# A change to a kernel

A Trainium2 kernel in raw Bass. Each change is traced through the code before it is run; then its result is given, and at the end why.

## The inputs

From the reference program:

~~~python
kernel_name = 'mk_xattn_seq_d1_seqx_r2_ba63a2'
_drawn_inputs = setup_inputs
def setup_inputs(seed: int=0):
    np.random.seed(seed)
    _w = jnp.asarray
    def _rec_inputs():
        import jax
        import jax.numpy as jnp
        _rk = jax.random.key(seed)
        x = -0.0003929 + 0.9999 * jax.random.normal(jax.random.fold_in(_rk, 1), (16, 512, 512), jnp.float32)
        _lenS = 512 - jax.random.randint(jax.random.fold_in(_rk, 7), (16,), 0, max(1, 512 // 4) + 1, jnp.int32)
        _lenS2 = 77 - jax.random.randint(jax.random.fold_in(_rk, 8), (16,), 0, max(1, 77 // 4) + 1, jnp.int32)
        _ctx_1024P = jax.random.normal(jax.random.fold_in(_rk, 11), (16, 16, 512), jnp.float32)
        _ctx_1024c = jax.random.dirichlet(jax.random.fold_in(_rk, 511), 0.3 * jnp.ones((16,), jnp.float32), (16, 77))
        _ctx_1024t = jnp.einsum('bsk,bkd->bsd', _ctx_1024c, _ctx_1024P)
        _ctx_1024t = _ctx_1024t * jax.lax.rsqrt(jnp.mean(jnp.square(_ctx_1024t)) + 1e-12) * 0.953939
        ctx_1024 = 2.81802e-05 + 1.00001 * (_ctx_1024t + 0.3 * jax.random.normal(jax.random.fold_in(_rk, 611), (16, 77, 512), jnp.float32))
        _validS = jnp.arange(512)[None, :] < _lenS[:, None]
        _validS2 = jnp.arange(77)[None, :] < _lenS2[:, None]
        _causal = jnp.tril(jnp.ones((512, 512), dtype=bool))
        mask_BxS_ff1 = jnp.where(jnp.ones((16, 512), dtype=bool), 1.0, 0.0).astype(jnp.float32)
        return (x, ctx_1024, mask_BxS_ff1)
    x, ctx_1024, mask_BxS_ff1 = _rec_inputs()
    def _L0_xattn_setup():
        import jax, jax.numpy as jnp
        import numpy as np
        B, L, D = (8, 1024, 512)
        key = jax.random.key(seed)
        ks = jax.random.split(key, 12)
        s = 1.0 / np.sqrt(D)
        return {'q': jax.random.normal(ks[0], (B, L, D), jnp.float32), 'k': jax.random.normal(ks[1], (B, L, D), jnp.float32), 'v': jax.random.normal(ks[2], (B, L, D), jnp.float32), 'mask': jnp.ones((B, L), jnp.float32), 'Wq': jax.random.normal(ks[3], (D, D), jnp.float32) * s, 'bq': jnp.zeros((D,), jnp.float32), 'Wk': jax.random.normal(ks[4], (D, D), jnp.float32) * s, 'bk': jnp.zeros((D,), jnp.float32), 'Wv': jax.random.normal(ks[5], (D, D), jnp.float32) * s, 'bv': jnp.zeros((D,), jnp.float32), 'Wg': jax.random.normal(ks[6], (2 * D, D), jnp.float32) * (1.0 / np.sqrt(2 * D)), 'bg': jnp.zeros((D,), jnp.float32)}
    _L0_xattn_all = _L0_xattn_setup()
    _L0_xattn_in = {k: v for k, v in _L0_xattn_all.items() if k in ('Wq', 'bq', 'Wk', 'bk', 'Wv', 'bv', 'Wg', 'bg')}
    del _L0_xattn_all
    return {'x': x, 'ctx_1024': ctx_1024, 'mask_BxS_ff1': mask_BxS_ff1, 'L0_xattn_Wq': _L0_xattn_in['Wq'], 'L0_xattn_bq': _L0_xattn_in['bq'], 'L0_xattn_Wk': _L0_xattn_in['Wk'], 'L0_xattn_bk': _L0_xattn_in['bk'], 'L0_xattn_Wv': _L0_xattn_in['Wv'], 'L0_xattn_bv': _L0_xattn_in['bv'], 'L0_xattn_Wg': _L0_xattn_in['Wg'], 'L0_xattn_bg': _L0_xattn_in['bg']}
def setup_inputs(seed=0):
    import zlib
    import numpy as np
    out = dict(_drawn_inputs(seed))
    spreads = {'L0_xattn_bq': (0.0, 0.551),
     'L0_xattn_bk': (0.0, 0.8),
     'L0_xattn_bv': (0.0, 0.1),
     'L0_xattn_bg': (0.0, 0.654)}
    factors = {}
    for name, (base, spread) in spreads.items():
        noise = np.random.default_rng([zlib.crc32(name.encode()), seed]).standard_normal(out[name].shape)
        drawn = base * np.exp(spread * noise) if base else spread * noise
        out[name] = jnp.asarray(drawn.astype(out[name].dtype))
    for name, factor in factors.items():
        out[name] = (out[name] * factor).astype(out[name].dtype)
    return out
~~~

## The kernel

This version passes the check below.

~~~python
from contextlib import ExitStack
import concourse.bass as bass
import concourse.mybir as mybir
from concourse.alu_op_type import AluOpType as ALU
F32 = mybir.dt.float32
F32R = mybir.dt.float32r
ACT = mybir.ActivationFunctionType
AX = mybir.AxisListType
P = 128
B, L, D = 16, 512, 512
S = 77
SP = S + 1
C = D // P
T = L // P
HI, LO = 0, 1
SCALE = float(D) ** -0.5
NT = B * T
KEYS = B * SP
KT = -(-KEYS // P)
KROWS = [min(P, KEYS - k * P) for k in range(KT)]
MB = 3
MCOLS = KEYS // MB
LO_A = 45
LO_B = S - LO_A
K_A, K_B = S + LO_A, S + LO_B
SB_ORDER = [12, 13, 14, 15] + list(range(12))
PRODUCTS = [(HI, HI), (HI, LO), (LO, HI)]
JOBS = [("g", c) for c in range(C)] + [("wqg", c) for c in range(C)]
JOBS += [("mt", m * C + c) for m in range(MB) for c in range(C)]
for _k in range(KT + 1):
    JOBS += [("vT", _k - 1)] if _k else []
    JOBS += [("v", _k)] if _k < KT else []
    JOBS += [("vg", _k - 1)] if _k else []
J = {s: n for n, s in enumerate(JOBS)}
NJ = len(JOBS)
def bank_of(n):
    return n if n < 2 * C else (n - NJ) % 5
def before_in_bank(n):
    return max([m for m in range(n) if bank_of(m) == bank_of(n)], default=-1) + 1
def last_in_bank(i):
    return max(m for m in range(NJ) if bank_of(m) == i) + 1
BASE = 16640
A0 = 0
B0 = 3 * 4096
C0 = B0 + 4096
D0 = C0 + 4096
E0 = D0 + 2 * C * KEYS
F0 = E0 + 4096
V0 = F0 + 4096
G0 = V0 + 4096
H0 = G0 + 3 * 2048
def build(nc, io):
    with ExitStack() as es:
        es.enter_context(nc.sbuf_tensor("slab", [P, 53120], F32))
        def sb(name, at, shape, dt=F32):
            return nc.alloc_sbuf_tensor_at(name, shape, dt, offset=BASE + 4 * at)
        def sem(name):
            return es.enter_context(nc.semaphore(name))
        bank = [es.enter_context(nc.psum_tensor(f"bank{i}", [P, 512], F32)) for i in range(8)]
        gate_ps, attn_ps, sT_ps, score_ps, turn_ps = bank[0:3], bank[3:5], bank[5], bank[6], bank[7]
        u_dram = nc.dram_tensor("u_dram", [2, D], F32, kind="Internal").ap()
        v_dram = nc.dram_tensor("v_dram", [KEYS, 2, 2 * D], F32, kind="Internal").ap()
        wkT = sb("wkT", A0, [P, 2, C, D], F32R)
        wqT = sb("wqT", A0 + 4096, [P, 2, C, D], F32R)
        wg1 = sb("wg1", A0 + 8192, [P, 2, C, D], F32R)
        mt = sb("mt", A0, [P, 2, C, KEYS], F32R)
        vT = [sb(f"vT{i}", A0 + 2 * C * KEYS + i * 1024, [P, 2, C, P], F32R) for i in range(2)]
        g_s = sb("g_s", B0, [P, 2, C, D], F32R)
        wg2 = sb("wg2", B0, [P, 2, C, D], F32R)
        wqg = sb("wqg", C0, [P, 2, C, D], F32R)
        ctxT = sb("ctxT", D0, [P, 2, C, KEYS], F32R)
        zeros = sb("zeros", D0, [P, D], mybir.dt.bfloat16)
        v_ext = [sb(f"v_ext{i}", D0 + i * 2048, [P, 2, 2 * D], F32R) for i in range(2)]
        wT = sb("wT", D0 + 4096, [P, 2, L], F32R)
        sT = sb("sT", D0 + 5120, [S, L])
        shifted = sb("shifted", D0 + 5632, [P, T, S])
        expd = sb("expd", D0 + 5952, [P, T, S])
        w_a = sb("w_a", D0 + 6272, [P, T, K_A])
        w_b = sb("w_b", D0 + 6784, [P, T, K_B])
        wv = sb("wv", E0, [P, 2, C, D], F32R)
        xT = [sb("xT0", F0, [P, 2, C, L], F32R), sb("xT1", E0, [P, 2, C, L], F32R)]
        ctxT_raw = sb("ctxT_raw", F0, [P, C, KEYS])
        wg1T_raw = sb("wg1T_raw", F0, [P, C, D])
        wg2_raw = sb("wg2_raw", F0 + 2048, [P, C, D])
        v_st = [sb(f"v_st{i}", V0 + i * 2048, [P, 2, 2 * D], F32R) for i in range(2)]
        out_sb = sb("out_sb", V0, [P, T, D])
        tanh_sb = sb("tanh_sb", V0 + 2048, [P, 2, D])
        prod_sb = sb("prod_sb", V0 + 3072, [P, 2, D])
        wqT_raw, wkT_raw, wg1_raw = (sb(n, G0 + i * 2048, [P, C, D]) for i, n in enumerate(("wqT_raw", "wkT_raw", "wg1_raw")))
        wq_rows, wv_raw, wk_rows = (sb(n, G0 + i * 2048, [P, C, D]) for i, n in enumerate(("wq_rows", "wv_raw", "wk_rows")))
        ctx_rows = [sb(f"ctx_rows{i}", G0 + i * 2048, [S, 4, D]) for i in range(3)] + [sb("ctx_rows3", F0, [S, 4, D])]
        x_raw = sb("x_raw", G0, [P, C, L])
        x_rows = [sb(f"x_rows{i}", G0 + (i + 1) * 2048, [P, T, D]) for i in range(2)]
        v_f = sb("v_f", H0, [P, D])
        bq_row = sb("bq_row", H0, [P, D])
        vg_f = sb("vg_f", H0 + 512, [P, D])
        bk_row = sb("bk_row", H0 + 512, [P, D])
        btot_pc = sb("btot_pc", H0 + 512, [P, D])
        bv_row = sb("bv_row", H0 + 1024, [P, D])
        btot_row = sb("btot_row", H0 + 1536, [P, D])
        u_row = sb("u_row", H0 + 2048, [P, D])
        dot_tmp = sb("dot_tmp", H0 + 2560, [P, D])
        ident = sb("ident", H0 + 3072, [P, P])
        mask_c = sb("mask_c", H0 + 3200, [P, NT])
        half_mask = sb("half_mask", H0 + 3264, [P, NT])
        sb_c = sb("sb_c", H0 + 3328, [S, B])
        sb_dot = sb("sb_dot", H0 + 3344, [S, B])
        wqbk_c = sb("wqbk_c", H0 + 3360, [P, C])
        u_c = sb("u_c", H0 + 3368, [P, C])
        gb_c = sb("gb_c", H0 + 3376, [P, C])
        bg_c = sb("bg_c", H0 + 3384, [P, C])
        btot_c = sb("btot_c", H0 + 3392, [P, C])
        bqbk = sb("bqbk", H0 + 3400, [P, 1])
        rowmax = sb("rowmax", H0 + 3408, [P, T])
        rowsum = sb("rowsum", H0 + 3416, [P, T])
        rinv = sb("rinv", H0 + 3424, [P, T])
        prob = shifted
        qk_in = [sem(f"qk_in{c}") for c in range(C)]
        wg1_in, ctxT_in = ([sem(f"{w}_in{c}") for c in range(C)] for w in ("wg1", "ctxT"))
        wq_rows_in, wk_rows_in, wg1T_in, wv_in, wg2_in = (sem(n) for n in ("wq_rows_in", "wk_rows_in", "wg1T_in", "wv_in", "wg2_in"))
        ctx_in = [sem(f"ctx_in{i}") for i in range(4)]
        brow_in, bv_in, bg_in, mask_in = sem("brow_in"), sem("bv_in"), sem("bg_in"), sem("mask_in")
        u_out, u_in, gb_out, gb_in = sem("u_out"), sem("u_in"), sem("gb_out"), sem("gb_in")
        v_stored, vg_stored = ([sem(f"{v}_stored{i}") for i in range(2)] for v in ("v", "vg"))
        vext_in = [sem(f"vext_in{i}") for i in range(2)]
        xT_in = [sem(f"xT_in{c}") for c in range(C)]
        x_in = [[sem(f"x_in{i}{t}") for t in range(T)] for i in range(2)]
        stored = [sem(f"stored{t}") for t in range(T)]
        zeros_made = sem("zeros_made")
        ident_zeroed, ident_made, half_made = sem("ident_zeroed"), sem("ident_made"), sem("half_made")
        qk_hi, qk_lo, wg1_hi, wg1_lo = sem("qk_hi"), sem("qk_lo"), sem("wg1_hi"), sem("wg1_lo")
        ctxT_hi, ctxT_lo = sem("ctxT_hi"), sem("ctxT_lo")
        wv_hi, wv_lo, wg2_hi, wg2_lo = sem("wv_hi"), sem("wv_lo"), sem("wg2_hi"), sem("wg2_lo")
        job_done, job_hi, job_drained = sem("job_done"), sem("job_hi"), sem("job_drained")
        v_hi, v_lo, vg_hi, vg_lo = sem("v_hi"), sem("v_lo"), sem("vg_hi"), sem("vg_lo")
        dots_made, btot_made, btot_turned, sb_made = sem("dots_made"), sem("btot_made"), sem("btot_turned"), sem("sb_made")
        xT_hi, xT_lo = sem("xT_hi"), sem("xT_lo")
        sT_done, sT_made, scores_done = sem("sT_done"), sem("sT_made"), sem("scores_done")
        max_made, shift_made, exp_made = sem("max_made"), sem("shift_made"), sem("exp_made")
        sum_made, rinv_made, prob_made = sem("sum_made"), sem("rinv_made"), sem("prob_made")
        prob_hi, prob_split = sem("prob_hi"), sem("prob_split")
        stacked_a, stacked_b = sem("stacked_a"), sem("stacked_b")
        wa_turned, wb_turned, wTa_made, wTb_made = sem("wa_turned"), sem("wb_turned"), sem("wTa_made"), sem("wTb_made")
        gate_done, attn_done = sem("gate_done"), sem("attn_done")
        tanh_made, prod_made, out_made = sem("tanh_made"), sem("prod_made"), sem("out_made")
        DOT = {n: i for i, n in enumerate(
            [("bqbk", 0)] + [("wqbk", c) for c in range(C)] + [("u", c) for c in range(C)]
            + [("gb", c) for c in range(C)] + [("sb", b) for b in SB_ORDER])}
        HALVED = {s: n + 1 for n, s in enumerate(s for s in JOBS if s[0] in ("g", "wqg", "mt", "vT"))}
        x_v = io["x"].rearrange("b (t p) d -> b t p d", p=P)
        out_v = io["out"].rearrange("b (t p) d -> b t p d", p=P)
        def f32(ap):
            return ap.bitcast(F32)
        def row(ap):
            return ap.rearrange("(a n) -> a n", a=1).broadcast_to([P, D])
        def mcols(m):
            return slice((m // C) * MCOLS, (m // C + 1) * MCOLS)
        block = es.enter_context(nc.Block())
        @block.sync
        def _(sync):
            for c in range(C):
                sync.dma_start(wqT_raw[:, c], io["wqT"][:, c]).then_inc(qk_in[c], 16)
            for c in range(C):
                sync.dma_start(wg1_raw[:, c], io["wg1"][:, c]).then_inc(wg1_in[c], 16)
            for c in range(C):
                sync.dma_start(ctxT_raw[:, c], io["ctxT"][:, c]).then_inc(ctxT_in[c], 16)
            sync.dma_start(bk_row[:, :], row(io["bk"])).then_inc(brow_in, 16)
            sync.dma_start(bq_row[:, :], row(io["bq"])).then_inc(brow_in, 16)
            sync.wait_ge(qk_hi, 2 * C)
            sync.wait_ge(qk_lo, 2 * C)
            sync.dma_start(wq_rows[:, :, :], io["wq"]).then_inc(wq_rows_in, 16)
            sync.dma_start(wv_raw[:, :, :], io["wv"]).then_inc(wv_in, 16)
            sync.dma_start(bv_row[:, :], row(io["bv"])).then_inc(bv_in, 16)
            sync.dma_start(bg_c[:, :], io["bg"]).then_inc(bg_in, 16)
            sync.dma_start(mask_c[:, :], io["mask"]).then_inc(mask_in, 16)
            sync.wait_ge(wg1_hi, C)
            sync.wait_ge(wg1_lo, C)
            sync.dma_start(wk_rows[:, :, :], io["wk"]).then_inc(wk_rows_in, 16)
            sync.wait_ge(ctxT_hi, C)
            sync.wait_ge(ctxT_lo, C)
            sync.dma_start(wg2_raw[:, :, :], io["wg2"]).then_inc(wg2_in, 16)
            sync.dma_start(wg1T_raw[:, :, :], io["wg1T"]).then_inc(wg1T_in, 16)
            def load_ctx(i):
                sync.dma_start(ctx_rows[i][:, :, :], io["ctx"][i * 4:(i + 1) * 4].rearrange("b k d -> k b d")).then_inc(ctx_in[i], 16)
            sync.wait_ge(dots_made, DOT["wqbk", C - 1] + 1)
            load_ctx(0)
            sync.wait_ge(wv_hi, C)
            sync.wait_ge(wv_lo, C)
            load_ctx(1)
            sync.wait_ge(dots_made, DOT["u", C - 1] + 1)
            sync.dma_start(u_dram[0].rearrange("(p c) -> p c", p=P), u_c[:, :]).then_inc(u_out, 16)
            load_ctx(2)
            sync.wait_ge(u_out, 16)
            sync.dma_start(u_row[:, :], row(u_dram[0])).then_inc(u_in, 16)
            sync.wait_ge(btot_made, 1)
            sync.dma_start(u_dram[1].rearrange("(p c) -> p c", p=P), btot_c[:, :]).then_inc(gb_out, 16)
            load_ctx(3)
            sync.wait_ge(gb_out, 16)
            sync.dma_start(btot_pc[:, :], row(u_dram[1])).then_inc(gb_in, 16)
            def load_rows(b, t):
                sync.dma_start(x_rows[b % 2][:, t, :], x_v[b, t]).then_inc(x_in[b % 2][t], 16)
            def load_xT(b, chunks=range(C)):
                for c in chunks:
                    sync.dma_start(x_raw[:, c], io["xT"][b, :, c]).then_inc(xT_in[c], 16)
            def store_v(k):
                i, n = k % 2, KROWS[k]
                sync.wait_ge(v_lo, k + 1)
                sync.dma_start(v_dram[k * P:k * P + n, :, 0:D], f32(v_st[i][0:n, :, 0:D])).then_inc(v_stored[i], 16)
            def store_vg(k):
                i, n = k % 2, KROWS[k]
                sync.wait_ge(vg_lo, k + 1)
                sync.dma_start(v_dram[k * P:k * P + n, :, D:2 * D], f32(v_st[i][0:n, :, D:2 * D])).then_inc(vg_stored[i], 16)
            def load_vext(b):
                i, r = b % 2, b * SP
                sync.dma_start(f32(v_ext[i][0:S, 0, :]), v_dram[r:r + S, HI, :]).then_inc(vext_in[i], 16)
                sync.dma_start(f32(v_ext[i][0:S, 1, :]), v_dram[r:r + S, HI, :]).then_inc(vext_in[i], 16)
                sync.dma_start(f32(v_ext[i][S:K_A, 0, :]), v_dram[r:r + LO_A, LO, :]).then_inc(vext_in[i], 16)
                sync.dma_start(f32(v_ext[i][S:K_B, 1, :]), v_dram[r + LO_A:r + S, LO, :]).then_inc(vext_in[i], 16)
            def wait_stored(tiles):
                for i in range(2):
                    sync.wait_ge(v_stored[i], 16 * ((tiles + 1 - i) // 2))
                    sync.wait_ge(vg_stored[i], 16 * ((tiles + 1 - i) // 2))
            for k in range(KT):
                store_v(k)
                if k >= 1:
                    store_vg(k - 1)
                if k == 5:
                    sync.wait_ge(dots_made, DOT["sb", 3] + 1)
                    load_xT(0, (0, 1))
                if k == 6:
                    load_xT(0, (2, 3))
                if k == 7:
                    sync.wait_ge(dots_made, DOT["sb", 7] + 1)
                    load_rows(0, 0)
                    load_rows(0, 1)
                if k == 8:
                    load_rows(0, 2)
                    load_rows(0, 3)
            sync.wait_ge(xT_lo, C)
            load_xT(1)
            sync.wait_ge(job_done, J["v", KT - 1] + 1)
            wait_stored(2)
            load_vext(0)
            load_vext(1)
            store_vg(KT - 1)
            sync.wait_ge(dots_made, DOT["sb", 11] + 1)
            for t in range(T):
                load_rows(1, t)
            wait_stored(KT)
            for b in range(B):
                if 1 <= b < B - 1:
                    sync.wait_ge(attn_done, b * T)
                    load_vext(b + 1)
                if b + 2 < B:
                    sync.wait_ge(xT_lo, (b + 2) * C)
                    load_xT(b + 2)
                for t in range(T):
                    sync.wait_ge(out_made, b * T + t + 1)
                    sync.dma_start(out_v[b, t], out_sb[:, t, :]).then_inc(stored[t], 16)
                    if b + 2 < B:
                        load_rows(b + 2, t)
            for t in range(T):
                sync.wait_ge(stored[t], 16 * B)
        @block.tensor
        def _(pe):
            def products(ps, lhs, rhs, chunks=range(C)):
                for c in chunks:
                    for n, (s, m) in enumerate(PRODUCTS):
                        last = pe.matmul(ps, lhs(s, c), rhs(m, c), start=(c == 0 and n == 0), stop=(c == C - 1 and n == 2))
                return last
            def bank_free(n):
                if before_in_bank(n):
                    pe.wait_ge(job_drained, before_in_bank(n))
            def ps_of(step):
                bank_free(J[step])
                return bank[bank_of(J[step])]
            pe.wait_ge(zeros_made, 1)
            for _ in range(12):
                pe.matmul(turn_ps[:, :], zeros[:, 0:P], zeros[:, :], start=True, stop=True)
            for c in range(C):
                pe.wait_ge(qk_lo, 2 * c + 2)
                for cc in range(C):
                    last = products(bank[bank_of(J["g", cc])][:, :], lambda s, c: wkT[:, s, c, cc * P:(cc + 1) * P],
                                    lambda s, c: wqT[:, s, c, :], (c,))
                    if c == C - 1:
                        last.then_inc(job_done, 1)
            for k in range(C):
                ps = ps_of(("wqg", k))
                for c in range(C):
                    if k == 0:
                        pe.wait_ge(wg1_lo, c + 1)
                    last = products(ps[:, :], lambda s, c: wqT[:, s, c, k * P:(k + 1) * P], lambda s, c: wg1[:, s, c, :], (c,))
                last.then_inc(job_done, 1)
            pe.wait_ge(ctxT_lo, C)
            for m in range(MB * C):
                k = m % C
                ps = ps_of(("mt", m))
                if m == 0:
                    pe.wait_ge(job_drained, J["g", C - 1] + 1)
                products(ps[:, 0:MCOLS], lambda s, c: g_s[:, s, c, k * P:(k + 1) * P],
                         lambda s, c: ctxT[:, s, c, mcols(m)]).then_inc(job_done, 1)
            def turn_v(k):
                n = KROWS[k]
                ps = ps_of(("vT", k))
                pe.wait_ge(job_drained, J["v", k] + 1)
                for c in range(C):
                    last = pe.transpose(ps[:, c * P:c * P + n], v_f[0:n, c * P:(c + 1) * P], ident[0:n, 0:n])
                last.then_inc(job_done, 1)
            def scores_T(b):
                pe.wait_ge(xT_lo, b * C + C)
                if b == 0:
                    pe.wait_ge(job_drained, max(last_in_bank(5), J["mt", MB * C - 1] + 1))
                else:
                    pe.wait_ge(sT_made, b)
                products(sT_ps[0:S, :], lambda s, c: mt[:, s, c, b * SP:b * SP + S], lambda s, c: xT[b % 2][:, s, c, :]).then_inc(sT_done, 1)
            def turn_scores(b):
                pe.wait_ge(sT_made, b + 1)
                if b == 0:
                    pe.wait_ge(job_drained, last_in_bank(6))
                else:
                    pe.wait_ge(wTb_made, b)
                for t in range(T):
                    last = pe.transpose(score_ps[:, t * S:(t + 1) * S], sT[:, t * P:(t + 1) * P], ident[0:S, 0:S])
                last.then_inc(scores_done, 1)
            for k in range(KT + 1):
                if k >= 1:
                    turn_v(k - 1)
                if k < KT:
                    n = KROWS[k]
                    ps = ps_of(("v", k))
                    if k == 0:
                        pe.wait_ge(wv_lo, C)
                    products(ps[0:n, :], lambda s, c: ctxT[:, s, c, k * P:k * P + n], lambda s, c: wv[:, s, c, :]).then_inc(job_done, 1)
                else:
                    scores_T(0)
                if k >= 1:
                    n = KROWS[k - 1]
                    ps = ps_of(("vg", k - 1))
                    if k == 1:
                        pe.wait_ge(wg2_lo, C)
                    pe.wait_ge(job_drained, J["vT", k - 1] + 1)
                    products(ps[0:n, :], lambda s, c: vT[(k - 1) % 2][:, s, c, 0:n], lambda s, c: wg2[:, s, c, :]).then_inc(job_done, 1)
            def gate_main(b, t, chunks=range(C)):
                n, q = b * T + t, slice(t * P, (t + 1) * P)
                if chunks[0] == 0:
                    if n >= 3:
                        pe.wait_ge(tanh_made, n - 2)
                    else:
                        pe.wait_ge(job_drained, last_in_bank(n))
                for c in chunks:
                    for s, m in PRODUCTS:
                        pe.matmul(gate_ps[n % 3][:, :], xT[b % 2][:, s, c, q], wqg[:, m, c, :],
                                  start=(c == 0 and (s, m) == PRODUCTS[0]), stop=False)
            def turn_probs(b):
                pe.wait_ge(prob_split, b + 1)
                pe.wait_ge(stacked_a, b + 1)
                pe.wait_ge(stacked_b, b + 1)
                if b == 0:
                    pe.wait_ge(job_drained, last_in_bank(7))
                for t in range(T):
                    last = pe.transpose(turn_ps[0:K_A, t * P:(t + 1) * P], w_a[:, t, :], ident[:, :])
                last.then_inc(wa_turned, 1)
                for t in range(T):
                    last = pe.transpose(score_ps[0:K_B, t * P:(t + 1) * P], w_b[:, t, :], ident[:, :])
                last.then_inc(wb_turned, 1)
            def attend(b, t):
                n, q, v = b * T + t, slice(t * P, (t + 1) * P), v_ext[b % 2]
                if t == 0:
                    pe.wait_ge(wTa_made, b + 1)
                    pe.wait_ge(wTb_made, b + 1)
                    pe.wait_ge(vext_in[b % 2], 64 * (b // 2 + 1))
                ps = gate_ps[n % 3]
                pe.matmul(ps[:, :], wT[0:K_A, 0, q], v[0:K_A, 0, D:2 * D], start=False, stop=False)
                pe.matmul(ps[:, :], wT[0:K_B, 1, q], v[0:K_B, 1, D:2 * D], start=False, stop=True).then_inc(gate_done, 1)
                if n >= 2:
                    pe.wait_ge(prod_made, n - 1)
                else:
                    pe.wait_ge(job_drained, last_in_bank(3 + n))
                ps = attn_ps[n % 2]
                pe.matmul(ps[:, :], wT[0:K_A, 0, q], v[0:K_A, 0, 0:D], start=True, stop=False)
                pe.matmul(ps[:, :], wT[0:K_B, 1, q], v[0:K_B, 1, 0:D], start=False, stop=True).then_inc(attn_done, 1)
            turn_scores(0)
            for b in range(B):
                more = b + 1 < B
                gate_main(b, 0)
                gate_main(b, 1, range(0, C // 2))
                turn_probs(b)
                gate_main(b, 1, range(C // 2, C))
                attend(b, 0)
                gate_main(b, 2)
                attend(b, 1)
                if more:
                    scores_T(b + 1)
                attend(b, 2)
                gate_main(b, 3, range(0, C // 2))
                if more:
                    turn_scores(b + 1)
                gate_main(b, 3, range(C // 2, C))
                attend(b, 3)
        @block.scalar
        def _(act):
            def hi(dst, src, made):
                act.activation(dst, src, ACT.Copy).then_inc(made, 1)
            def job_hi_of(step, dst, src):
                act.wait_ge(job_done, J[step] + 1)
                act.activation(dst, src, ACT.Copy).then_inc(job_hi, 1)
            def xT_hi_of(b):
                for c in range(C):
                    act.wait_ge(xT_in[c], 16 * (b + 1))
                    act.activation(xT[b % 2][:, HI, c], x_raw[:, c], ACT.Copy).then_inc(xT_hi, 1)
            for c in range(C):
                act.dma_start(wkT_raw[:, c], io["wkT"][:, c]).then_inc(qk_in[c], 16)
            for c in range(C):
                act.wait_ge(qk_in[c], 32)
                hi(wqT[:, HI, c], wqT_raw[:, c], qk_hi)
                hi(wkT[:, HI, c], wkT_raw[:, c], qk_hi)
            for c in range(C):
                act.wait_ge(wg1_in[c], 16)
                hi(wg1[:, HI, c], wg1_raw[:, c], wg1_hi)
            for c in range(C):
                job_hi_of(("g", c), g_s[:, HI, c], bank[bank_of(J["g", c])][:, :])
            for c in range(C):
                act.wait_ge(ctxT_in[c], 16)
                hi(ctxT[:, HI, c], ctxT_raw[:, c], ctxT_hi)
                job_hi_of(("wqg", c), wqg[:, HI, c], bank[bank_of(J["wqg", c])][:, :])
            act.wait_ge(dots_made, DOT["wqbk", C - 1] + 1)
            for m in range(MB * C):
                k = m % C
                act.wait_ge(job_done, J["mt", m] + 1)
                act.activation(mt[:, HI, k, mcols(m)], bank[bank_of(J["mt", m])][:, 0:MCOLS], ACT.Identity,
                               bias=wqbk_c[:, k:k + 1]).then_inc(job_hi, 1)
                if m == 2:
                    act.wait_ge(wv_in, 16)
                    for c in range(C):
                        hi(wv[:, HI, c], wv_raw[:, c], wv_hi)
            act.wait_ge(wg2_in, 16)
            act.wait_ge(job_done, J["mt", MB * C - 1] + 1)
            for c in range(C):
                hi(wg2[:, HI, c], wg2_raw[:, c], wg2_hi)
            for k in range(KT + 1):
                if k >= 1:
                    n = KROWS[k - 1]
                    ps = bank[bank_of(J["vT", k - 1])][:, :].rearrange("p (c k) -> p c k", c=C)
                    job_hi_of(("vT", k - 1), vT[(k - 1) % 2][:, HI, :, 0:n], ps[:, :, 0:n])
                if k < KT:
                    n = KROWS[k]
                    act.wait_ge(job_drained, J["v", k] + 1)
                    if k >= 2:
                        act.wait_ge(v_stored[k % 2], 16 * (k // 2))
                    hi(v_st[k % 2][0:n, HI, 0:D], v_f[0:n, :], v_hi)
                if k == 7:
                    act.wait_ge(dots_made, DOT["sb", 15] + 1)
                    act.wait_ge(wg2_lo, C)
                    xT_hi_of(0)
                if k >= 1:
                    n = KROWS[k - 1]
                    act.wait_ge(job_drained, J["vg", k - 1] + 1)
                    if k - 1 >= 2:
                        act.wait_ge(vg_stored[(k - 1) % 2], 16 * ((k - 1) // 2))
                    hi(v_st[(k - 1) % 2][0:n, HI, D:2 * D], vg_f[0:n, :], vg_hi)
            def exps(b):
                act.wait_ge(shift_made, b + 1)
                act.activation(expd[:, :, :], shifted[:, :, :], ACT.Exp, scale=SCALE).then_inc(exp_made, 1)
            def stack_probs(b):
                act.wait_ge(prob_hi, b + 1)
                act.activation(w_a[:, :, S:K_A], w_a[:, :, 0:LO_A], ACT.Copy).then_inc(stacked_a, 1)
                act.activation(w_b[:, :, S:K_B], w_a[:, :, LO_A:S], ACT.Copy).then_inc(stacked_b, 1)
            def tanh_tile(b, t):
                n = b * T + t
                act.wait_ge(gate_done, n + 1)
                if n >= 2:
                    act.wait_ge(prod_made, n - 1)
                if n < 2:
                    for i in range(2):
                        act.wait_ge(v_stored[i], 16 * ((KT + 1 - i) // 2))
                        act.wait_ge(vg_stored[i], 16 * ((KT + 1 - i) // 2))
                act.activation(tanh_sb[:, n % 2, :], gate_ps[n % 3][:, :], ACT.Tanh, scale=0.5).then_inc(tanh_made, 1)
            exps(0)
            for b in range(B):
                more = b + 1 < B
                stack_probs(b)
                if more:
                    xT_hi_of(b + 1)
                act.wait_ge(wa_turned, b + 1)
                act.activation(wT[0:K_A, 0, :], turn_ps[0:K_A, :], ACT.Copy).then_inc(wTa_made, 1)
                act.wait_ge(wb_turned, b + 1)
                act.activation(wT[0:K_B, 1, :], score_ps[0:K_B, :], ACT.Copy).then_inc(wTb_made, 1)
                tanh_tile(b, 0)
                tanh_tile(b, 1)
                tanh_tile(b, 2)
                if more:
                    exps(b + 1)
                tanh_tile(b, 3)
        @block.vector
        def _(dve):
            def lo(dst, src, hi_, sem_, value, made):
                dve.wait_ge(sem_, value)
                dve.tensor_tensor(dst, src, f32(hi_), ALU.subtract).then_inc(made, 1)
            def job_lo_of(step, dst, src, hi_):
                dve.wait_ge(job_hi, HALVED[step])
                dve.tensor_tensor(dst, src, f32(hi_), ALU.subtract).then_inc(job_drained, 1)
            def dot(name, rows, row_, col):
                if DOT[name]:
                    dve.wait_ge(dots_made, DOT[name])
                dve.tensor_tensor_reduce(dot_tmp[0:rows.shape[0], :], rows, row_, 1.0, 0.0, ALU.mult, ALU.add, col).then_inc(dots_made, 1)
            def ctx_dot(b):
                if b == SB_ORDER[0]:
                    dve.wait_ge(u_in, 16)
                dve.wait_ge(ctx_in[b // 4], 16)
                dot(("sb", b), ctx_rows[b // 4][:, b % 4, :], u_row[0:S, :], sb_dot[:, b:b + 1])
            def add_sb(b):
                dve.wait_ge(sT_done, b + 1)
                dve.tensor_scalar(sT[:, :], sT_ps[0:S, :], sb_c[:, b:b + 1], None, ALU.add).then_inc(sT_made, 1)
            dve.memset(zeros[:, :], 0.0).then_inc(zeros_made, 1)
            for c in range(C):
                lo(wqT[:, LO, c], wqT_raw[:, c], wqT[:, HI, c], qk_hi, 2 * c + 1, qk_lo)
                lo(wkT[:, LO, c], wkT_raw[:, c], wkT[:, HI, c], qk_hi, 2 * c + 2, qk_lo)
            for c in range(C):
                lo(wg1[:, LO, c], wg1_raw[:, c], wg1[:, HI, c], wg1_hi, c + 1, wg1_lo)
            for c in range(C):
                job_lo_of(("g", c), g_s[:, LO, c], bank[bank_of(J["g", c])][:, :], g_s[:, HI, c])
            for c in range(C):
                lo(ctxT[:, LO, c], ctxT_raw[:, c], ctxT[:, HI, c], ctxT_hi, c + 1, ctxT_lo)
                job_lo_of(("wqg", c), wqg[:, LO, c], bank[bank_of(J["wqg", c])][:, :], wqg[:, HI, c])
            dve.wait_ge(brow_in, 32)
            dot(("bqbk", 0), bq_row[:, :], bk_row[:, :], bqbk[:, 0:1])
            dve.wait_ge(wq_rows_in, 16)
            for c in range(C):
                dot(("wqbk", c), wq_rows[:, c], bk_row[:, :], wqbk_c[:, c:c + 1])
            dve.wait_ge(dots_made, DOT["wqbk", C - 1] + 1)
            for m in range(MB * C):
                k = m % C
                dve.wait_ge(job_hi, HALVED["mt", m])
                dve.scalar_tensor_tensor(mt[:, LO, k, mcols(m)], bank[bank_of(J["mt", m])][:, 0:MCOLS], wqbk_c[:, k:k + 1],
                                         f32(mt[:, HI, k, mcols(m)]), ALU.add, ALU.subtract).then_inc(job_drained, 1)
                if m in (2, 3, 4, 5):
                    c = m - 2
                    if c == 0:
                        dve.wait_ge(wk_rows_in, 16)
                    dot(("u", c), wk_rows[:, c], bq_row[:, :], u_c[:, c:c + 1])
                if m in (6, 7, 8, 9):
                    c = m - 6
                    if c == 0:
                        dve.wait_ge(wg1T_in, 16)
                        dve.wait_ge(bg_in, 16)
                    dot(("gb", c), wg1T_raw[:, c], bq_row[:, :], gb_c[:, c:c + 1])
                if m == 10:
                    dve.wait_ge(dots_made, DOT["gb", C - 1] + 1)
                    dve.tensor_tensor(btot_c[:, :], gb_c[:, :], bg_c[:, :], ALU.add).then_inc(btot_made, 1)
                    dve.wait_ge(mask_in, 16)
                    dve.tensor_scalar(half_mask[:, :], mask_c[:, :], 0.5, None, ALU.mult).then_inc(half_made, 1)
            for k in range(KT + 1):
                if k >= 1:
                    n = KROWS[k - 1]
                    ps = bank[bank_of(J["vT", k - 1])][:, :].rearrange("p (c k) -> p c k", c=C)
                    job_lo_of(("vT", k - 1), vT[(k - 1) % 2][:, LO, :, 0:n], ps[:, :, 0:n], vT[(k - 1) % 2][:, HI, :, 0:n])
                if 1 <= k <= B // 2:
                    ctx_dot(SB_ORDER[2 * k - 2])
                if k < KT:
                    n = KROWS[k]
                    if k == 0:
                        dve.wait_ge(bv_in, 16)
                        dve.wait_ge(dots_made, DOT["gb", C - 1] + 1)
                    else:
                        dve.wait_ge(v_hi, k)
                        dve.wait_ge(v_lo, k)
                    dve.wait_ge(job_done, J["v", k] + 1)
                    dve.tensor_tensor(v_f[0:n, :], bank[bank_of(J["v", k])][0:n, :], bv_row[0:n, :], ALU.add).then_inc(job_drained, 1)
                if 1 <= k <= B // 2:
                    ctx_dot(SB_ORDER[2 * k - 1])
                if k == KT:
                    add_sb(0)
                if k >= 1:
                    n = KROWS[k - 1]
                    if k == 1:
                        dve.wait_ge(gb_in, 16)
                        dve.tensor_copy(btot_row[:, :].rearrange("p (c k) -> p c k", c=C),
                                        btot_pc[:, :].rearrange("p (k c) -> p c k", c=C)).then_inc(btot_turned, 1)
                        dve.wait_ge(btot_turned, 1)
                    else:
                        dve.wait_ge(vg_hi, k - 1)
                        dve.wait_ge(vg_lo, k - 1)
                    dve.wait_ge(job_done, J["vg", k - 1] + 1)
                    dve.tensor_tensor(vg_f[0:n, :], bank[bank_of(J["vg", k - 1])][0:n, :], btot_row[0:n, :], ALU.add).then_inc(job_drained, 1)
                if k == KT - 1:
                    dve.wait_ge(dots_made, DOT["sb", SB_ORDER[-1]] + 1)
                    dve.tensor_scalar(sb_c[:, :], sb_dot[:, :], bqbk[0:S, 0:1], None, ALU.add).then_inc(sb_made, 1)
                    dve.wait_ge(sb_made, 1)
            def softmax_max(b):
                sc = score_ps[:, 0:T * S].rearrange("p (t k) -> p t k", t=T)
                dve.wait_ge(scores_done, b + 1)
                dve.tensor_reduce(rowmax[:, :], sc, AX.X, ALU.max).then_inc(max_made, 1)
                dve.wait_ge(max_made, b + 1)
                dve.tensor_tensor(shifted[:, :, :], sc, rowmax[:, :].unsqueeze(2).broadcast_to([P, T, S]), ALU.subtract).then_inc(shift_made, 1)
            def softmax_rest(b):
                dve.wait_ge(exp_made, b + 1)
                dve.tensor_reduce(rowsum[:, :], expd[:, :, :], AX.X, ALU.add).then_inc(sum_made, 1)
                dve.wait_ge(sum_made, b + 1)
                dve.reciprocal(rinv[:, :], rowsum[:, :]).then_inc(rinv_made, 1)
                dve.wait_ge(rinv_made, b + 1)
                dve.tensor_tensor(prob[:, :, :], expd[:, :, :], rinv[:, :].unsqueeze(2).broadcast_to([P, T, S]), ALU.mult).then_inc(prob_made, 1)
                dve.wait_ge(prob_made, b + 1)
                dve.tensor_copy(w_a[:, :, 0:S].bitcast(F32R), prob[:, :, :]).then_inc(prob_hi, 1)
                dve.wait_ge(prob_hi, b + 1)
                dve.tensor_tensor(w_b[:, :, 0:S].bitcast(F32R), prob[:, :, :], w_a[:, :, 0:S], ALU.subtract).then_inc(prob_split, 1)
            def product(b, t):
                n = b * T + t
                dve.wait_ge(tanh_made, n + 1)
                dve.wait_ge(attn_done, n + 1)
                if n >= 2:
                    dve.wait_ge(out_made, n - 1)
                dve.scalar_tensor_tensor(prod_sb[:, n % 2, :], tanh_sb[:, n % 2, :], 1.0, attn_ps[n % 2][:, :],
                                         ALU.add, ALU.mult).then_inc(prod_made, 1)
            def output(b, t):
                n = b * T + t
                dve.wait_ge(prod_made, n + 1)
                dve.wait_ge(x_in[b % 2][t], 16 * (b // 2 + 1))
                if b:
                    dve.wait_ge(stored[t], b * 16)
                elif t == 0:
                    dve.wait_ge(half_made, 1)
                dve.scalar_tensor_tensor(out_sb[:, t, :], prod_sb[:, n % 2, :], half_mask[:, n:n + 1],
                                         x_rows[b % 2][:, t, :], ALU.mult, ALU.add).then_inc(out_made, 1)
            softmax_max(0)
            softmax_rest(0)
            for b in range(B):
                more = b + 1 < B
                product(b, 0)
                output(b, 0)
                product(b, 1)
                output(b, 1)
                if more:
                    add_sb(b + 1)
                product(b, 2)
                if more:
                    softmax_max(b + 1)
                output(b, 2)
                if more:
                    softmax_rest(b + 1)
                product(b, 3)
                output(b, 3)
        @block.gpsimd
        def _(pool):
            def lo(dst, src, hi_, made):
                pool.tensor_tensor(dst, src, f32(hi_), ALU.subtract).then_inc(made, 1)
            def xT_lo_of(b):
                for c in range(C):
                    pool.wait_ge(xT_hi, b * C + c + 1)
                    lo(xT[b % 2][:, LO, c], x_raw[:, c], xT[b % 2][:, HI, c], xT_lo)
            pool.memset(ident[:, :], 0.0).then_inc(ident_zeroed, 1)
            pool.wait_ge(ident_zeroed, 1)
            pool.affine_select(out=ident[:, :], in_=ident[:, :], compare_op=ALU.not_equal, fill=1.0, base=0,
                               pattern=[[-1, P]], channel_multiplier=1).then_inc(ident_made, 1)
            for c in range(C):
                pool.wait_ge(wv_hi, c + 1)
                lo(wv[:, LO, c], wv_raw[:, c], wv[:, HI, c], wv_lo)
            for c in range(C):
                pool.wait_ge(wg2_hi, c + 1)
                lo(wg2[:, LO, c], wg2_raw[:, c], wg2[:, HI, c], wg2_lo)
            for k in range(KT + 1):
                if k < KT:
                    n = KROWS[k]
                    pool.wait_ge(v_hi, k + 1)
                    lo(v_st[k % 2][0:n, LO, 0:D], v_f[0:n, :], v_st[k % 2][0:n, HI, 0:D], v_lo)
                if k == 7:
                    xT_lo_of(0)
                if k >= 1:
                    n = KROWS[k - 1]
                    pool.wait_ge(vg_hi, k)
                    lo(v_st[(k - 1) % 2][0:n, LO, D:2 * D], vg_f[0:n, :], v_st[(k - 1) % 2][0:n, HI, D:2 * D], vg_lo)
            for b in range(1, B):
                xT_lo_of(b)
def kernel(**inputs):
    import numpy as np
    import concourse.bacc as bacc
    from concourse.bass_utils import run_bass_kernel_spmd
    def chunks(w):
        return np.ascontiguousarray(w.reshape(C, P, -1).transpose(1, 0, 2))
    x, ctx = np.asarray(inputs["x"]), np.asarray(inputs["ctx_1024"])
    wq, wk, wv, wg = (np.asarray(inputs[f"L0_xattn_W{n}"]) for n in "qkvg")
    bq, bk, bv, bg = (np.asarray(inputs[f"L0_xattn_b{n}"]) for n in "qkvg")
    ctx_p = np.concatenate([ctx, np.zeros((B, 1, D), ctx.dtype)], axis=1).reshape(KEYS, D)
    laid = {
        "x": np.ascontiguousarray(x),
        "xT": np.ascontiguousarray(x.transpose(0, 2, 1).reshape(B, C, P, L).transpose(0, 2, 1, 3)),
        "ctx": np.ascontiguousarray(ctx.reshape(B, S, C, P).transpose(0, 1, 3, 2).reshape(B, S, D)),
        "ctxT": chunks(ctx_p.T),
        "mask": np.ascontiguousarray(np.asarray(inputs["mask_BxS_ff1"]).reshape(B * T, P).T),
        "wqT": chunks(wq.T), "wq": chunks(wq), "wkT": chunks(wk.T), "wk": chunks(wk), "wv": chunks(wv),
        "wg1": chunks(wg[0:D]), "wg2": chunks(wg[D:2 * D]), "wg1T": chunks(wg[0:D].T),
        "bq": np.ascontiguousarray(bq), "bk": np.ascontiguousarray(bk), "bv": np.ascontiguousarray(bv),
        "bg": np.ascontiguousarray(bg.reshape(C, P).T),
    }
    nc = bacc.Bacc("TRN2", target_bir_lowering=False, num_devices=1)
    arrays, io = {}, {}
    for name, a in laid.items():
        arrays[f"in_{name}"] = a
        io[name] = nc.dram_tensor(f"in_{name}", a.shape, mybir.dt.from_np(a.dtype), kind="ExternalInput").ap()
    io["out"] = nc.dram_tensor("out_y", (B, L, D), F32, kind="ExternalOutput").ap()
    build(nc, io)
    r = run_bass_kernel_spmd(nc, [arrays], core_ids=[0])
    return r.results[0]["out_y"]
~~~

## The check

Each version is built for the chip and then run in the instruction-level simulator with its race detector on. The run must end, and the outputs must be finite and agree with the reference within bounds. A version can fail by a data race, a semaphore race, a deadlock, NaN or inf, wrong values, a read of memory that it has not written, or a refusal by the build. The simulator fills memory that was never written with NaN and refuses most reads of bytes that still belong to an earlier tile.

## Change 1, to the kernel above

~~~diff
--- before.py
+++ after.py
@@ -20,9 +20,10 @@
 KROWS = [min(P, KEYS - k * P) for k in range(KT)]
 MB = 3
 MCOLS = KEYS // MB
-LO_A = 45
-LO_B = S - LO_A
-K_A, K_B = S + LO_A, S + LO_B
+Q = 32
+TOP = 3 * Q
+DUP = S - (TOP - S)
+K_B = TOP + DUP - Q
 SB_ORDER = [12, 13, 14, 15] + list(range(12))
 PRODUCTS = [(HI, HI), (HI, LO), (LO, HI)]
 JOBS = [("g", c) for c in range(C)] + [("wqg", c) for c in range(C)]
@@ -75,8 +76,7 @@
         sT = sb("sT", D0 + 5120, [S, L])
         shifted = sb("shifted", D0 + 5632, [P, T, S])
         expd = sb("expd", D0 + 5952, [P, T, S])
-        w_a = sb("w_a", D0 + 6272, [P, T, K_A])
-        w_b = sb("w_b", D0 + 6784, [P, T, K_B])
+        prob = sb("prob", D0 + 6272, [P, T, TOP])
         wv = sb("wv", E0, [P, 2, C, D], F32R)
         xT = [sb("xT0", F0, [P, 2, C, L], F32R), sb("xT1", E0, [P, 2, C, L], F32R)]
         ctxT_raw = sb("ctxT_raw", F0, [P, C, KEYS])
@@ -114,7 +114,6 @@
         rowmax = sb("rowmax", H0 + 3408, [P, T])
         rowsum = sb("rowsum", H0 + 3416, [P, T])
         rinv = sb("rinv", H0 + 3424, [P, T])
-        prob = shifted
         qk_in = [sem(f"qk_in{c}") for c in range(C)]
         wg1_in, ctxT_in = ([sem(f"{w}_in{c}") for c in range(C)] for w in ("wg1", "ctxT"))
         wq_rows_in, wk_rows_in, wg1T_in, wv_in, wg2_in = (sem(n) for n in ("wq_rows_in", "wk_rows_in", "wg1T_in", "wv_in", "wg2_in"))
@@ -138,9 +137,8 @@
         sT_done, sT_made, scores_done = sem("sT_done"), sem("sT_made"), sem("scores_done")
         max_made, shift_made, exp_made = sem("max_made"), sem("shift_made"), sem("exp_made")
         sum_made, rinv_made, prob_made = sem("sum_made"), sem("rinv_made"), sem("prob_made")
-        prob_hi, prob_split = sem("prob_hi"), sem("prob_split")
-        stacked_a, stacked_b = sem("stacked_a"), sem("stacked_b")
-        wa_turned, wb_turned, wTa_made, wTb_made = sem("wa_turned"), sem("wb_turned"), sem("wTa_made"), sem("wTb_made")
+        prob_twice, turned = sem("prob_twice"), sem("turned")
+        wT_zeroed, wT_top, wTa_made, wTb_made, wT_lo = sem("wT_zeroed"), sem("wT_top"), sem("wTa_made"), sem("wTb_made"), sem("wT_lo")
         gate_done, attn_done = sem("gate_done"), sem("attn_done")
         tanh_made, prod_made, out_made = sem("tanh_made"), sem("prod_made"), sem("out_made")
         DOT = {n: i for i, n in enumerate(
@@ -214,8 +212,9 @@
                 i, r = b % 2, b * SP
                 sync.dma_start(f32(v_ext[i][0:S, 0, :]), v_dram[r:r + S, HI, :]).then_inc(vext_in[i], 16)
                 sync.dma_start(f32(v_ext[i][0:S, 1, :]), v_dram[r:r + S, HI, :]).then_inc(vext_in[i], 16)
-                sync.dma_start(f32(v_ext[i][S:K_A, 0, :]), v_dram[r:r + LO_A, LO, :]).then_inc(vext_in[i], 16)
-                sync.dma_start(f32(v_ext[i][S:K_B, 1, :]), v_dram[r + LO_A:r + S, LO, :]).then_inc(vext_in[i], 16)
+                sync.dma_start(f32(v_ext[i][S:TOP, 0, :]), v_dram[r + DUP:r + S, LO, :]).then_inc(vext_in[i], 16)
+                sync.dma_start(f32(v_ext[i][TOP:P, 0, :]), v_dram[r:r + Q, LO, :]).then_inc(vext_in[i], 16)
+                sync.dma_start(f32(v_ext[i][S:K_B, 1, :]), v_dram[r + DUP - (K_B - S):r + DUP, LO, :]).then_inc(vext_in[i], 16)
             def wait_stored(tiles):
                 for i in range(2):
                     sync.wait_ge(v_stored[i], 16 * ((tiles + 1 - i) // 2))
@@ -224,23 +223,23 @@
                 store_v(k)
                 if k >= 1:
                     store_vg(k - 1)
-                if k == 5:
+                if k == 4:
                     sync.wait_ge(dots_made, DOT["sb", 3] + 1)
                     load_xT(0, (0, 1))
+                if k == 5:
+                    load_xT(0, (2, 3))
                 if k == 6:
-                    load_xT(0, (2, 3))
-                if k == 7:
                     sync.wait_ge(dots_made, DOT["sb", 7] + 1)
                     load_rows(0, 0)
                     load_rows(0, 1)
-                if k == 8:
+                if k == 7:
                     load_rows(0, 2)
                     load_rows(0, 3)
-            sync.wait_ge(xT_lo, C)
-            load_xT(1)
             sync.wait_ge(job_done, J["v", KT - 1] + 1)
             wait_stored(2)
             load_vext(0)
+            sync.wait_ge(xT_lo, C)
+            load_xT(1)
             load_vext(1)
             store_vg(KT - 1)
             sync.wait_ge(dots_made, DOT["sb", 11] + 1)
@@ -318,7 +317,7 @@
                 if b == 0:
                     pe.wait_ge(job_drained, last_in_bank(6))
                 else:
-                    pe.wait_ge(wTb_made, b)
+                    pe.wait_ge(shift_made, b)
                 for t in range(T):
                     last = pe.transpose(score_ps[:, t * S:(t + 1) * S], sT[:, t * P:(t + 1) * P], ident[0:S, 0:S])
                 last.then_inc(scores_done, 1)
@@ -352,32 +351,32 @@
                         pe.matmul(gate_ps[n % 3][:, :], xT[b % 2][:, s, c, q], wqg[:, m, c, :],
                                   start=(c == 0 and (s, m) == PRODUCTS[0]), stop=False)
             def turn_probs(b):
-                pe.wait_ge(prob_split, b + 1)
-                pe.wait_ge(stacked_a, b + 1)
-                pe.wait_ge(stacked_b, b + 1)
+                pe.wait_ge(prob_made, b + 1)
+                pe.wait_ge(prob_twice, b + 1)
                 if b == 0:
                     pe.wait_ge(job_drained, last_in_bank(7))
+                else:
+                    pe.wait_ge(wTb_made, b)
+                    pe.wait_ge(wT_lo, b)
                 for t in range(T):
-                    last = pe.transpose(turn_ps[0:K_A, t * P:(t + 1) * P], w_a[:, t, :], ident[:, :])
-                last.then_inc(wa_turned, 1)
-                for t in range(T):
-                    last = pe.transpose(score_ps[0:K_B, t * P:(t + 1) * P], w_b[:, t, :], ident[:, :])
-                last.then_inc(wb_turned, 1)
+                    last = pe.transpose(turn_ps[0:TOP, t * P:(t + 1) * P], prob[:, t, :], ident[:, :])
+                last.then_inc(turned, 1)
             def attend(b, t):
                 n, q, v = b * T + t, slice(t * P, (t + 1) * P), v_ext[b % 2]
                 if t == 0:
                     pe.wait_ge(wTa_made, b + 1)
                     pe.wait_ge(wTb_made, b + 1)
-                    pe.wait_ge(vext_in[b % 2], 64 * (b // 2 + 1))
+                    pe.wait_ge(wT_lo, b + 1)
+                    pe.wait_ge(vext_in[b % 2], 80 * (b // 2 + 1))
                 ps = gate_ps[n % 3]
-                pe.matmul(ps[:, :], wT[0:K_A, 0, q], v[0:K_A, 0, D:2 * D], start=False, stop=False)
+                pe.matmul(ps[:, :], wT[:, 0, q], v[:, 0, D:2 * D], start=False, stop=False)
                 pe.matmul(ps[:, :], wT[0:K_B, 1, q], v[0:K_B, 1, D:2 * D], start=False, stop=True).then_inc(gate_done, 1)
                 if n >= 2:
                     pe.wait_ge(prod_made, n - 1)
                 else:
                     pe.wait_ge(job_drained, last_in_bank(3 + n))
                 ps = attn_ps[n % 2]
-                pe.matmul(ps[:, :], wT[0:K_A, 0, q], v[0:K_A, 0, 0:D], start=True, stop=False)
+                pe.matmul(ps[:, :], wT[:, 0, q], v[:, 0, 0:D], start=True, stop=False)
                 pe.matmul(ps[:, :], wT[0:K_B, 1, q], v[0:K_B, 1, 0:D], start=False, stop=True).then_inc(attn_done, 1)
             turn_scores(0)
             for b in range(B):
@@ -461,10 +460,15 @@
             def exps(b):
                 act.wait_ge(shift_made, b + 1)
                 act.activation(expd[:, :, :], shifted[:, :, :], ACT.Exp, scale=SCALE).then_inc(exp_made, 1)
-            def stack_probs(b):
-                act.wait_ge(prob_hi, b + 1)
-                act.activation(w_a[:, :, S:K_A], w_a[:, :, 0:LO_A], ACT.Copy).then_inc(stacked_a, 1)
-                act.activation(w_b[:, :, S:K_B], w_a[:, :, LO_A:S], ACT.Copy).then_inc(stacked_b, 1)
+            def high_probs(b):
+                act.wait_ge(turned, b + 1)
+                if b == 0:
+                    act.wait_ge(wT_zeroed, 1)
+                else:
+                    act.wait_ge(attn_done, b * T)
+                act.activation(wT[0:TOP, 0, :], turn_ps[0:TOP, :], ACT.Copy).then_inc(wT_top, 1)
+                act.activation(wT[TOP:P, 0, :], turn_ps[0:Q, :], ACT.Copy).then_inc(wTa_made, 1)
+                act.activation(wT[TOP:P, 1, :], turn_ps[Q:2 * Q, :], ACT.Copy).then_inc(wTb_made, 1)
             def tanh_tile(b, t):
                 n = b * T + t
                 act.wait_ge(gate_done, n + 1)
@@ -478,13 +482,9 @@
             exps(0)
             for b in range(B):
                 more = b + 1 < B
-                stack_probs(b)
+                high_probs(b)
                 if more:
                     xT_hi_of(b + 1)
-                act.wait_ge(wa_turned, b + 1)
-                act.activation(wT[0:K_A, 0, :], turn_ps[0:K_A, :], ACT.Copy).then_inc(wTa_made, 1)
-                act.wait_ge(wb_turned, b + 1)
-                act.activation(wT[0:K_B, 1, :], score_ps[0:K_B, :], ACT.Copy).then_inc(wTb_made, 1)
                 tanh_tile(b, 0)
                 tanh_tile(b, 1)
                 tanh_tile(b, 2)
@@ -598,11 +598,13 @@
                 dve.wait_ge(sum_made, b + 1)
                 dve.reciprocal(rinv[:, :], rowsum[:, :]).then_inc(rinv_made, 1)
                 dve.wait_ge(rinv_made, b + 1)
-                dve.tensor_tensor(prob[:, :, :], expd[:, :, :], rinv[:, :].unsqueeze(2).broadcast_to([P, T, S]), ALU.mult).then_inc(prob_made, 1)
-                dve.wait_ge(prob_made, b + 1)
-                dve.tensor_copy(w_a[:, :, 0:S].bitcast(F32R), prob[:, :, :]).then_inc(prob_hi, 1)
-                dve.wait_ge(prob_hi, b + 1)
-                dve.tensor_tensor(w_b[:, :, 0:S].bitcast(F32R), prob[:, :, :], w_a[:, :, 0:S], ALU.subtract).then_inc(prob_split, 1)
+                if b:
+                    dve.wait_ge(turned, b)
+                dve.tensor_tensor(prob[:, :, 0:S], expd[:, :, :], rinv[:, :].unsqueeze(2).broadcast_to([P, T, S]), ALU.mult).then_inc(prob_made, 1)
+                dve.tensor_tensor(prob[:, :, S:TOP], expd[:, :, DUP:S], rinv[:, :].unsqueeze(2).broadcast_to([P, T, TOP - S]), ALU.mult).then_inc(prob_twice, 1)
+            def low_probs(b):
+                dve.wait_ge(wT_top, b + 1)
+                dve.tensor_tensor(wT[0:S, 1, :], turn_ps[0:S, :], f32(wT[0:S, 0, :]), ALU.subtract).then_inc(wT_lo, 1)
             def product(b, t):
                 n = b * T + t
                 dve.wait_ge(tanh_made, n + 1)
@@ -621,10 +623,14 @@
                     dve.wait_ge(half_made, 1)
                 dve.scalar_tensor_tensor(out_sb[:, t, :], prod_sb[:, n % 2, :], half_mask[:, n:n + 1],
                                          x_rows[b % 2][:, t, :], ALU.mult, ALU.add).then_inc(out_made, 1)
+            dve.wait_ge(job_done, J["v", KT - 1] + 1)
+            dve.memset(f32(wT[2 * Q:TOP, 1, :]), 0.0).then_inc(wT_zeroed, 1)
             softmax_max(0)
             softmax_rest(0)
+            dve.wait_ge(wT_zeroed, 1)
             for b in range(B):
                 more = b + 1 < B
+                low_probs(b)
                 product(b, 0)
                 output(b, 0)
                 product(b, 1)
~~~

### Trace

1. Hunks in order.
- Constants: Q=32, TOP=96, DUP=77-19=58, K_B=96+58-32=122.
- `w_a`, `w_b` go; `prob` is [P,4,96] at D0+6272; the alias to `shifted` goes.
- New semaphores `prob_twice`, `turned`, `wT_zeroed`, `wT_top`, `wT_lo`.
- `load_vext`: five DMAs.
- Sync: `load_xT(0)` and `load_rows(0)` one k earlier; `load_xT(1)` after `load_vext(0)`.
- `turn_scores` waits on `shift_made`.
- `turn_probs`: one transpose set into `turn_ps` (bank 7).
- `attend`: waits `wT_lo`, `vext_in` 80 per load; first matmul K=128.
- ScalarE `high_probs`: three copies out of `turn_ps`, placed before `xT_hi_of`.
- VectorE: two writes of `prob`, `low_probs`, a memset of `wT[64:96,1]`.

2. Arithmetic of the stacking. Rows of `turn_ps`: 0..76 are keys 0..76, 77..95 are keys 58..76.
- Half 0: rows 0..76 p_hi × v_hi; rows 77..95 p_hi[58:77] × v_lo[58:77]; rows 96..127 p_hi[0:32] × v_lo[0:32].
- Half 1: rows 0..76 p_lo × v_hi; rows 77..95 zero; rows 96..121 p_hi[32:58].
- `v_ext[S:K_B,1]` has 45 rows from `r + 58 - 45 = r+13` to `r+58`: row 96 holds key 32, row 121 key 57. These match; rows 77..95 hold finite v_lo[13:32] times zero.

The p_hi × v_lo term covers 0..31, 32..57, 58..76 once each. Five DMAs give 80 per load, equal to `80 * (b // 2 + 1)`.

3. Space and first writes. `prob` spans D0+6272..D0+6656, inside D (2·4·1248 = 9984 words) and past `expd` (ends D0+6260). Columns 0:77 and 77:96 are both written before `turn_probs` (`prob_made`, `prob_twice`). `wT` aliases `ctxT`; the memset follows `dve.wait_ge(job_done, J["v", KT - 1] + 1)`, the last reader of `ctxT`. Rows 77..95 of half 1 are never rewritten. `low_probs` rewrites rows 64..76 after `dve.wait_ge(wT_zeroed, 1)`. Every row read by `attend` has a writer.

4. Operand legality. Partition starts are 0, 32, 64, 96 with 32-row spans for the shifted copies. `low_probs` has one PSUM input and one SBUF input, both from partition 0. The memset writes `wT` through an `f32` view although matmuls read it as float32r; whether the builder objects, the Trainium skill does not say, and the verdict does not rest on it. The same holds for the partition shift from 0..31 to 96..127 on ScalarE.

5. Earlier sync loads, deadlock? At k=4 sync needs `dots_made >= DOT["sb",3]+1`. SB_ORDER puts batch 3 at index 7, issued at VectorE k=4 as `SB_ORDER[2k-1]`. Before it VectorE waits `v_hi`, `v_lo` ≥ 4 and the v job 4. ScalarE's `hi` for v tile 3 needs `v_stored[1] >= 16`, stored at sync k=1. Sync itself at k=4 needs `v_lo >= 5` and `vg_lo >= 4`; the vg add for tile 3 follows that dot on VectorE and needs only stores from k≤2. No cycle. At k=6, batch 7 is index 11, issued at VectorE k=6, the same pattern. `x_raw` overwrites `ctx_rows0` (batches 0..3) and `x_rows[0]` overwrites `ctx_rows1` (4..7), each behind its dot count. The move of `load_xT(1)` keeps `xT_lo >= C` in front of it.

6. `turn_scores(b)` on bank 6. Its only reader is now `softmax_max(b-1)`, whose last read increments `shift_made` to b. `pe.wait_ge(shift_made, b)` closes it.

7. `prob` reuse. `dve.wait_ge(turned, b)` orders the rewrite after the transposes of batch b-1. `shifted` is rewritten in `softmax_max(b+1)` after `softmax_rest(b)` waited on `exp_made >= b+1`. `expd` is rewritten by `exps(b+1)`, behind `shift_made` ← `scores_done` ← TensorE past `turn_probs(b)`, which waited on both `prob` semaphores. Ordered.

8. Bank 7 and `wT` against TensorE. `turn_probs(b)` waits `wTb_made >= b` and `wT_lo >= b`, and `attend(b-1,0)` waited `wTa_made`. `high_probs(b)` waits `attn_done >= 4b` before overwriting `wT`; `low_probs(b)` inherits that through `wT_top`. `attend(b,0)` waits for all writers (`wT_top` through `wT_lo`).

9. ScalarE order. `xT_hi_of(b+1)` overwrites `xT[(b+1)%2]`, last read by `gate_main(b-1,3)`; `attn_done >= 4b` follows it in matmul order. For b=0, `xT1` aliases `wv`, and `turned >= 1` comes after all v jobs. No wait of `high_probs(b)` depends on later ScalarE work: `turned` needs `softmax_rest(b)`, which needs `exps(b)`, issued in the previous trip.

10. Bank 7 between ScalarE and VectorE. At b=0 ScalarE issues, with no wait among them:
- `act.activation(wT[0:TOP, 0, :], turn_ps[0:TOP, :], ...)`, `wT_top` → 1
- a read of `turn_ps[0:Q, :]`, quadrant 0, `wTa_made`
- a read of `turn_ps[Q:2 * Q, :]`, quadrant 1, `wTb_made`

VectorE's `low_probs(0)` waits only `wT_top >= 1`, then reads `turn_ps[0:S, :]`, quadrants 0, 1, 2 of bank 7. Is that read ordered against the second and third ScalarE copies? VectorE waits on neither `wTa_made` nor `wTb_made`, and ScalarE does not wait on `wT_lo`. At b=0 VectorE is idle at that wait after `softmax_rest(0)`, so it starts when the first copy completes, just as ScalarE runs the two 512-column copies. At b=7 and b=15 it arrives after `output(b-1,3)`, gated by `attn_done >= 4b` like ScalarE, and again nothing orders the pair.

The Trainium skill, PSUM — Partial Sum Buffer, states that two engines on one bank × quadrant at once raise `PSUM_COLLISION`, ScalarE read with VectorE read included, and that colliding reads mostly return wrong data. Quadrants 0 and 1 are shared here. The passing code keeps such pairs apart: `job_lo_of` waits on `job_hi`, after which ScalarE leaves that bank. The SBUF sides are disjoint (rows 0..76 of half 1 against rows 96..127), so the conflict lies on the PSUM bank alone.

11. Weighing. Shapes, counts, first writes and the reordered loads close. The fault found is the pair of unordered reads of bank 7 in step 10, present in every batch and first met at b=0. A build refusal from step 4 would come earlier but has no support in the printed lines. A pass would need read-against-read bank conflicts to go unflagged. The forecast is a PSUM bank conflict on `turn_ps` between `low_probs(0)` and the later copies of `high_probs(0)`.

Verdict before the run: it fails with a data race (chance of passing: 27 in 100).

### Result

The version failed with a data race.

~~~text
PsumBankConflict: PSUM bank conflict (core 0): DVE READ(bank7) and the earlier Activation READ(bank7) both use PSUM bank 7, partitions 0-31, and nothing orders them: the earlier instruction is Activation instruction #85 and engine DVE is only synchronized with Activation instructions through #84.
Prior Instruction I-3030 : ACT Activation out=[dt.float32r@wT_62_set+98304:[[1024, 32], [1, 512]]] in=[dt.float32@bank7_set:[[512, 32], [1, 512]], 0, 1, 0] func=ActivationFunctionType.Copy  update:S[wTa_made]++1
Current Instruction I-3735 : DVE TensorTensor wait:S[wT_top]>=1 out=[dt.float32r@wT_62_set+512:[[1024, 77], [1, 512]]] in=[dt.float32@bank7_set:[[512, 77], [1, 512]], dt.float32@wT_62_set:[[1024, 77], [1, 512]]] op=AluOpType.subtract  update:S[wT_lo]++1
~~~

## Trying a fix

Step 10 found this fault. Activation #85, I-3030, is the `wTa_made` copy of `turn_ps[0:Q, :]`; DVE I-3735 in `low_probs` waits only `wT_top`, which covers Activation through #84. The third copy, `wTb_made`, is equally unordered. VectorE must wait for that last ScalarE read too.

~~~diff
--- before.py
+++ after.py
@@ -605,4 +605,5 @@
             def low_probs(b):
                 dve.wait_ge(wT_top, b + 1)
+                dve.wait_ge(wTb_made, b + 1)
                 dve.tensor_tensor(wT[0:S, 1, :], turn_ps[0:S, :], f32(wT[0:S, 0, :]), ALU.subtract).then_inc(wT_lo, 1)
             def product(b, t):
~~~

`wTb_made` is incremented by the last ScalarE copy, in queue order behind the `wTa_made` copy, so all three bank 7 reads precede `low_probs(b)`. Its next increment needs `attn_done` of this batch, hence `wT_lo` and the new wait, so no semaphore race or cycle arises. Space and DMA counts stay unchanged. The remaining risk is a numerical or ordering fault that the early stop hid; the recount of `wT`, `prob` and bank 6 shows none. Chance of passing: 90 in 100.

The patched version passed the check.

The run confirms that the wait on `wTb_made` orders `low_probs(b)` behind all of ScalarE's reads of bank 7, and the check found no other fault behind the first; the patched version was not run on a chip. The patch cures the fault. It gives up the overlap of `low_probs` with the two later copies, which share quadrants 0 and 1 with it. The whole of change 1 stays.

## Why change 1 failed

The deciding rule is that two engines may not use one bank × quadrant at once, even when both only read. The Trainium skill, PSUM — Partial Sum Buffer, states it. By that page an overlap on a chip raises `PSUM_COLLISION` and readers mostly get wrong data, so a chip would be harmed (not run). Before the change VectorE did not read `turn_ps` in the batch loop: the low parts were made from `prob` and `w_a` in SBUF, and ScalarE alone read bank 7 there.

The trace in hindsight. Step 10 decided it, and it holds. Its second pair, the copy from `turn_ps[Q:2 * Q, :]` in quadrant 1, is not in the message and was not run alone; the wait of the patched version covers it too.

The doubts of step 4 are settled for the build and the simulator only: the `f32` memset of `wT` and ScalarE's writes to partitions 96..127 from lower partitions were accepted. The patched version keeps the stacking of step 2 and the earlier loads of step 5. The doubt of step 11 is settled: read against read is flagged.

To carry over. When a change lets ScalarE and VectorE both read one PSUM bank, list every read by quadrant. Each pair of reads in a shared quadrant must be ordered, in either direction. Where one wait is to put the second engine behind all of the first engine's reads, its semaphore must come from the last of those reads or from later work ordered after it, not from an earlier read.
